# Two-layer max-aggregation GNN with residual layer norm in raw Bass: ordering the Vector and Scalar reads of the lookup bank

A Trainium2 kernel in raw Bass, reviewed for correctness before it was run.

## The reference

~~~python
import numpy as np
import jax
import jax.numpy as jnp
def _softmax(x, axis=-1):
    return jax.nn.softmax(x, axis=axis)
def _gelu(x):
    return jax.nn.gelu(x, approximate=True)
def _silu(x):
    return jax.nn.silu(x)
def _sigmoid(x):
    return jax.nn.sigmoid(x)
def _layernorm(x, axis=-1, eps=1e-05):
    m = jnp.mean(x, axis=axis, keepdims=True)
    v = jnp.var(x, axis=axis, keepdims=True)
    return (x - m) / jnp.sqrt(v + eps)
def _scatter_add(tgt, idx, src, axis=0):
    return tgt.at[idx].add(src)
def _segment_sum(src, seg, n):
    return jax.ops.segment_sum(src, seg, n)
kernel_name = 'mk_gnn_resnorm_d1_gnn_r64_7cd2ed'
def setup_inputs(seed: int=0):
    np.random.seed(seed)
    _w = jnp.asarray
    def _rec_inputs():
        import jax
        import jax.numpy as jnp
        _gk = jax.random.key(seed)
        x = -0.0001006 + 1 * jax.random.normal(jax.random.fold_in(_gk, 1), (100000, 96), jnp.float32)
        src = jax.random.randint(jax.random.fold_in(_gk, 2), (25000,), 0, 100000, jnp.int32)
        dst = jnp.minimum((100000 * jax.random.uniform(jax.random.fold_in(_gk, 3), (25000,)) ** 2.0).astype(jnp.int32), 99999)
        _o = jnp.argsort(dst, stable=True)
        src = src[_o]
        dst = dst[_o]
        edge_attr_32 = 0.000196303 + 1.00016 * jax.random.normal(jax.random.fold_in(_gk, 11), (25000, 32), jnp.float32)
        return (x, src, dst, edge_attr_32)
    x, src, dst, edge_attr_32 = _rec_inputs()
    def _L0_gnn_setup():
        import jax, jax.numpy as jnp
        import numpy as np
        N, E = (50000, 12500)
        DIN = DOUT = 96
        DE = 32
        def _egnn_conv(x, src, dst, edge_attr, W_msg, W_edge, W_root, b):
            msg = x[src] @ W_msg + edge_attr @ W_edge
            agg = jax.ops.segment_max(msg, dst, num_segments=x.shape[0])
            agg = jnp.where(jnp.isneginf(agg), 0.0, agg)
            return agg + x @ W_root + b
        key = jax.random.key(seed)
        ks = jax.random.split(key, 10)
        rn = lambda k, sh, sc: jax.random.normal(k, sh, jnp.float32) * sc
        return {'X': rn(ks[0], (N, DIN), 1.0), 'edge_index': jax.random.randint(ks[1], (2, E), 0, N, jnp.int32), 'edge_attr': rn(ks[2], (E, DE), 1.0), 'W1_msg': rn(ks[3], (DIN, DOUT), DIN ** (-0.5)), 'W1_edge': rn(ks[4], (DE, DOUT), DE ** (-0.5)), 'W1_root': rn(ks[5], (DIN, DOUT), DIN ** (-0.5)), 'b1': jnp.zeros((DOUT,), jnp.float32), 'W2_msg': rn(ks[6], (DOUT, DOUT), DOUT ** (-0.5)), 'W2_edge': rn(ks[7], (DE, DOUT), DE ** (-0.5)), 'W2_root': rn(ks[8], (DOUT, DOUT), DOUT ** (-0.5)), 'b2': jnp.zeros((DOUT,), jnp.float32)}
    _L0_gnn_all = _L0_gnn_setup()
    _L0_gnn_in = {k: v for k, v in _L0_gnn_all.items() if k in ('W1_msg', 'W1_edge', 'W1_root', 'b1', 'W2_msg', 'W2_edge', 'W2_root', 'b2')}
    del _L0_gnn_all
    return {'x': x, 'src': src, 'dst': dst, 'edge_attr_32': edge_attr_32, 'L0_gnn_W1_msg': _L0_gnn_in['W1_msg'], 'L0_gnn_W1_edge': _L0_gnn_in['W1_edge'], 'L0_gnn_W1_root': _L0_gnn_in['W1_root'], 'L0_gnn_b1': _L0_gnn_in['b1'], 'L0_gnn_W2_msg': _L0_gnn_in['W2_msg'], 'L0_gnn_W2_edge': _L0_gnn_in['W2_edge'], 'L0_gnn_W2_root': _L0_gnn_in['W2_root'], 'L0_gnn_b2': _L0_gnn_in['b2']}
def reference(x, src, dst, edge_attr_32, L0_gnn_W1_msg, L0_gnn_W1_edge, L0_gnn_W1_root, L0_gnn_b1, L0_gnn_W2_msg, L0_gnn_W2_edge, L0_gnn_W2_root, L0_gnn_b2):
    import jax
    import jax.numpy as jnp
    def _L0_gnn_ref(X, edge_index, edge_attr, W1_msg, W1_edge, W1_root, b1, W2_msg, W2_edge, W2_root, b2):
        import jax, jax.numpy as jnp
        import numpy as np
        N, E = (50000, 12500)
        DIN = DOUT = 96
        DE = 32
        def _egnn_conv(x, src, dst, edge_attr, W_msg, W_edge, W_root, b):
            msg = x[src] @ W_msg + edge_attr @ W_edge
            agg = jax.ops.segment_max(msg, dst, num_segments=x.shape[0])
            agg = jnp.where(jnp.isneginf(agg), 0.0, agg)
            return agg + x @ W_root + b
        src, dst = (edge_index[0], edge_index[1])
        c1 = jax.nn.leaky_relu(_egnn_conv(X, src, dst, edge_attr, W1_msg, W1_edge, W1_root, b1))
        c2 = jax.nn.leaky_relu(_egnn_conv(c1, src, dst, edge_attr, W2_msg, W2_edge, W2_root, b2))
        return c2
    edge_index = jnp.stack([src, dst])
    x = _layernorm(x + _L0_gnn_ref(x, edge_index, edge_attr_32, L0_gnn_W1_msg, L0_gnn_W1_edge, L0_gnn_W1_root, L0_gnn_b1, L0_gnn_W2_msg, L0_gnn_W2_edge, L0_gnn_W2_root, L0_gnn_b2), axis=-1)
    return x
_drawn_inputs = setup_inputs
def setup_inputs(seed=0):
    import zlib
    import numpy as np
    out = dict(_drawn_inputs(seed))
    spreads = {'L0_gnn_b1': (0.0, 0.1), 'L0_gnn_b2': (0.0, 0.1)}
    factors = {}
    for name, (base, spread) in spreads.items():
        noise = np.random.default_rng([zlib.crc32(name.encode()), seed]).standard_normal(out[name].shape)
        drawn = base * np.exp(spread * noise) if base else spread * noise
        out[name] = jnp.asarray(drawn.astype(out[name].dtype))
    for name, factor in factors.items():
        out[name] = (out[name] * factor).astype(out[name].dtype)
    return out
~~~

## The kernel before

This version failed with a data race:

~~~text
PsumBankConflict: PSUM bank conflict (core 0): Activation READ(p_look) and the earlier DVE READ(p_look) both use PSUM bank 7, partitions 0-31, and nothing orders them: the earlier instruction is DVE instruction #20 and engine Activation is only synchronized with DVE instructions through #15. Two engines may not access one 2048-byte PSUM bank within the same 32-partition quadrant at the same time, reads included and whether or not their bytes overlap (here partitions 0-127 on DVE and 0-127 on Activation): the bank is one single-ported RAM per partition and the hardware does not arbitrate. On trn2 the NEFF runs to completion and NRT reports TRAINIUM_NC_ERROR_TYPE_PSUM_COLLISION (NRT_EXEC_COMPLETED_WITH_ERR, code 1004), a colliding read can return corrupted data and a colliding Activation or DVE write is mostly dropped; measured for every pairing of a PE write, an Activation read or write and a DVE read or write in one block, clean across quadrants and across banks. Order the two with a semaphore wait, or put them on different banks. (neuron-cc's scheduler fences such pairs, in a pass concourse does not run; Tile serializes the accesses to each PSUM bank.)
Prior Instruction I-1943 : DVE TensorCopy out=[dt.float32@n_bk_set+1:[[196, 128], [1, 1]]] in=[dt.float32@p_look_set+393:[[512, 128], [1, 1]]]  update:S[le_counted]++1
[cut]
~~~

~~~python
from contextlib import ExitStack
import concourse.bass as bass
from concourse import mybir
N, E, D, DE = 100000, 25000, 96, 32
P = 128
Q = 4
GE = P * Q
G = -(-E // GE)
EP = G * GE
R = 8
CN = P * R
C = -(-(N + 1) // CN)
NP = C * CN
HR = R // 2
HN = CN // 2
BK = EP // P
FLT_MAX = 3.4028234663852886e38
SLOPE = 0.01
EPS = 1e-5
assert C == 2 * G and G % 2 == 1 and HN == GE and EP > E
ALU = mybir.AluOpType
ACT = mybir.ActivationFunctionType
F32 = mybir.dt.float32
I32 = mybir.dt.int32
class Step:
    def __init__(self, k, o):
        self.n = k * 2 + o
        self.par = o % 2
        self.turn = k + o // 2
    def past(self, d):
        return not isinstance(self.n, int) or self.n > d
def build(nc, xrows, xcols, ea_t, src_q, dst_q, dst_next_q, src_flat, dst_b, dst_prev_b, dst_shift_b,
          w1_msg, w1_edge, w1_root, b1, w2_msg, w2_edge, w2_root, b2, out):
    with ExitStack() as ctx:
        def sb(name, shape, dt=F32):
            return ctx.enter_context(nc.sbuf_tensor(name, shape, dt))
        def sem(name):
            return ctx.enter_context(nc.semaphore(name))
        def sem2(name):
            return [sem(name + "0"), sem(name + "1")]
        table1 = nc.dram_tensor("table1", [EP + 1, D], F32).ap()
        same_run = nc.dram_tensor("same_run", [EP], F32).ap()
        root_src = nc.dram_tensor("root_src", [G, D, GE], F32).ap()
        h1_dst = nc.dram_tensor("h1_dst", [G, D, GE], F32).ap()
        wm = [sb("wm1", [P, D]), sb("wm2", [P, D])]
        wr1 = sb("wr1", [D, D])
        wr2 = sb("wr2", [D + 1, D])
        b1c = sb("b1c", [D, 1])
        ident = sb("ident", [P, P])
        epsc = sb("epsc", [P, 1])
        zrow = sb("zrow", [1, D])
        srci = sb("srci", [P, G * Q], I32)
        dsti = sb("dsti", [P, G * Q], I32)
        dstn = sb("dstn", [P, G * Q], I32)
        srcf = sb("srcf", [P, G * Q])
        nsrcf = sb("nsrcf", [P, G * Q])
        outf = sb("outf", [P, G * Q])
        outi = sb("outi", [P, G * Q], I32)
        aggi = sb("aggi", [P, G * Q], I32)
        n_le = sb("n_le", [P, G * Q])
        n_sg = sb("n_sg", [P, G * Q])
        n_bk = sb("n_bk", [P, G * Q])
        dstb = sb("dstb", [P, BK], I32)
        dstp = sb("dstp", [P, BK], I32)
        dsts = sb("dsts", [P, BK], I32)
        pivot = sb("pivot", [P, 1])
        steps = sb("steps", [P, BK + 1])
        runs = sb("runs", [P, BK])
        idx_s = sb("idx_s", [P, 2, Q], I32)
        idx_d = sb("idx_d", [P, 2, Q], I32)
        idx_o = sb("idx_o", [P, 2, Q], I32)
        junk_v = sb("junk_v", [P, 2, BK])
        junk_a = sb("junk_a", [P, 2, BK])
        XT = sb("XT", [D, 2, CN])
        H1 = sb("H1", [D + 1, 2, HN])
        C2 = sb("C2", [P, 2, HR, D])
        Y = sb("Y", [P, 2, R, D])
        ST = sb("ST", [P, R, 6])
        MV = sb("MV", [P, 2, R, 2])
        SD = sb("SD", [P, 2, R])
        RS = sb("RS", [P, R])
        XG = sb("XG", [P, 2, Q, D])
        XD = sb("XD", [P, 2, Q, D])
        XS = sb("XS", [P, 2, GE])
        XDT = sb("XDT", [D, 2, GE])
        SB = sb("SB", [P, 2, GE], I32)
        GEQ = sb("GEQ", [P, 2, GE])
        RUN = sb("RUN", [D, 2, GE])
        SC = sb("SC", [D, 2, GE])
        RT = sb("RT", [D, 2, GE])
        HD = sb("HD", [D + 1, 2, GE])
        ROW = sb("ROW", [P, 2, Q, D])
        CE = sb("CE", [P, 2, Q, D])
        YE = sb("YE", [P, G * Q, D])
        STE = sb("STE", [P, Q, 6])
        MVE = sb("MVE", [P, 2, Q, 2])
        SDE = sb("SDE", [P, 2, Q])
        RSE = sb("RSE", [P, Q])
        OUTR = sb("OUTR", [P, 2, Q, D])
        def ps(name):
            return ctx.enter_context(nc.psum_tensor(name, [P, 512], F32))
        p_h1, p_c2, p_x = ps("p_h1"), ps("p_c2"), ps("p_x")
        p_src, p_dst, p_msg, p_row, p_look = ps("p_src"), ps("p_dst"), ps("p_msg"), ps("p_row"), ps("p_look")
        def turned(t):
            return t.rearrange("m (q p) -> m p q", q=Q)
        def in_order(t):
            return t.rearrange("m (p q) -> m p q", q=Q)
        def rows4(t):
            return t[:, 0:Q * D].rearrange("p (q f) -> p q f", q=Q)
        weights_in = sem("weights_in")
        index_in = sem("index_in")
        buckets_in = sem("buckets_in")
        xt_in = sem2("xt_in")
        ea_in = sem2("ea_in")
        run_in = sem2("run_in")
        srcs_in = sem2("srcs_in")
        root_in = sem2("root_in")
        hd_in = sem2("hd_in")
        xg_in = sem2("xg_in")
        xd_in = sem2("xd_in")
        runs_out = sem("runs_out")
        zero_out = sem("zero_out")
        row_out = sem2("row_out")
        root_out = sem2("root_out")
        hd_out = sem2("hd_out")
        y_out = sem2("y_out")
        xd_kept = sem2("xd_kept")
        staged = sem2("staged")
        scattered = sem2("scattered")
        const_set = sem("const_set")
        ident_set = sem("ident_set")
        prep = sem("prep")
        runs_set = sem("runs_set")
        look_set = sem("look_set")
        src_set = sem("src_set")
        outi_set = sem("outi_set")
        aggi_set = sem("aggi_set")
        idx_copied = sem("idx_copied")
        h1_mm = sem("h1_mm")
        h1_act = sem("h1_act")
        h1_leaky = sem("h1_leaky")
        x_turned = sem("x_turned")
        c2_mm = sem("c2_mm")
        c2_act = sem("c2_act")
        c2_leaky = sem("c2_leaky")
        y_sum = sem("y_sum")
        stats = sem("stats")
        mean_var = sem("mean_var")
        std = sem("std")
        rstd = sem("rstd")
        y_ready = sem("y_ready")
        src_turned = sem("src_turned")
        dst_turned = sem("dst_turned")
        xs_ready = sem("xs_ready")
        xdt_ready = sem("xdt_ready")
        msg_mm = sem("msg_mm")
        root_mm = sem("root_mm")
        rootd_mm = sem("rootd_mm")
        root_act = sem("root_act")
        geq_ready = sem("geq_ready")
        looked = sem("looked")
        le_counted = sem("le_counted")
        sg_counted = sem("sg_counted")
        scanned = sem("scanned")
        hd_sum = sem("hd_sum")
        hd_ready = sem("hd_ready")
        row_turned = sem("row_turned")
        row_ready = sem("row_ready")
        agg_sum = sem("agg_sum")
        c2e_mm = sem("c2e_mm")
        c2e_act = sem("c2e_act")
        c2e_leaky = sem("c2e_leaky")
        ye_sum = sem("ye_sum")
        stats_e = sem("stats_e")
        mean_var_e = sem("mean_var_e")
        std_e = sem("std_e")
        rstd_e = sem("rstd_e")
        ye_ready = sem("ye_ready")
        block = ctx.enter_context(nc.Block())
        def all_groups(eng, slot, first=0):
            slot(0, 0)
            slot(0, 1)
            with eng.Fori(1, G // 2) as k:
                slot(k, 0)
                slot(k, 1)
            slot(G // 2, 0)
        @block.sync
        def _(sp):
            sp.dma_start(srci[:], src_q).then_inc(index_in, 16)
            sp.dma_start(dsti[:], dst_q).then_inc(index_in, 16)
            sp.dma_start(dstn[:], dst_next_q).then_inc(index_in, 16)
            sp.dma_start(dstb[:], dst_b).then_inc(buckets_in, 16)
            sp.dma_start(dstp[:], dst_prev_b).then_inc(buckets_in, 16)
            sp.dma_start(dsts[:], dst_shift_b).then_inc(buckets_in, 16)
            sp.dma_start(wm[0][0:D, :], w1_msg).then_inc(weights_in, 16)
            sp.dma_start(wm[0][D:P, :], w1_edge).then_inc(weights_in, 16)
            sp.dma_start(wm[1][0:D, :], w2_msg).then_inc(weights_in, 16)
            sp.dma_start(wm[1][D:P, :], w2_edge).then_inc(weights_in, 16)
            sp.dma_start(wr1[:], w1_root).then_inc(weights_in, 16)
            sp.dma_start(wr2[0:D, :], w2_root).then_inc(weights_in, 16)
            sp.dma_start(wr2[D:D + 1, :], b2).then_inc(weights_in, 16)
            sp.dma_start(b1c[:], b1).then_inc(weights_in, 16)
            sp.wait_ge(const_set, 1)
            sp.dma_start(table1[EP:EP + 1, :], zrow[:]).then_inc(zero_out, 16)
            sp.wait_ge(runs_set, 1)
            sp.dma_start(same_run.rearrange("(b j) -> b j", b=P), runs[:]).then_inc(runs_out, 16)
            sp.wait_ge(runs_out, 16)
            def load_dense(c):
                if c.past(1):
                    sp.wait_ge(x_turned, c.n * 2 - 2)
                sp.dma_start(XT[:, c.par, :], xcols[:, bass.ds(c.n * CN, CN)]).then_inc(xt_in[c.par], 16)
            def load_edges(s, g):
                if s.past(1):
                    sp.wait_ge(msg_mm, s.n - 1)
                sp.dma_start(XS[D:P, s.par, :], ea_t[:, bass.ds(g.n * GE, GE)]).then_inc(ea_in[s.par], 16)
                if s.past(1):
                    sp.wait_ge(scanned, s.n - 1)
                sp.dma_start(RUN[:, s.par, :], same_run[bass.ds(g.n * GE, GE)].partition_broadcast(D))\
                  .then_inc(run_in[s.par], 16)
            def store_dense(c):
                sp.wait_ge(y_ready, c.n + 1)
                sp.dma_start(out[bass.ds(c.n * CN, CN), :].rearrange("(p r) f -> p (r f)", p=P),
                             Y[:, c.par, :, :].rearrange("p r f -> p (r f)")).then_inc(y_out[c.par], 16)
            def store_a(g):
                sp.wait_ge(xd_in[g.par], (g.turn + 1) * 16 * Q)
                sp.dma_start(YE[:, bass.ds(g.n * Q, Q), :].rearrange("p q f -> p (q f)"),
                             XD[:, g.par, :, :].rearrange("p q f -> p (q f)")).then_inc(xd_kept[g.par], 16)
                sp.wait_ge(root_act, g.n + 1)
                sp.dma_start(root_src[bass.ds(g.n, 1), :, :].rearrange("g d e -> d (g e)"),
                             RT[:, g.par, :]).then_inc(root_out[g.par], 16)
                sp.wait_ge(hd_ready, g.n + 1)
                sp.dma_start(h1_dst[bass.ds(g.n, 1), :, :].rearrange("g d e -> d (g e)"),
                             HD[0:D, g.par, :]).then_inc(hd_out[g.par], 16)
                sp.wait_ge(row_ready, g.n + 1)
                sp.dma_start(table1[bass.ds(g.n * GE, GE), :].rearrange("(p q) f -> p (q f)", p=P),
                             ROW[:, g.par, :, :].rearrange("p q f -> p (q f)")).then_inc(row_out[g.par], 16)
            def slot_a(k, o):
                s = Step(k, o)
                load_dense(s)
                load_edges(s, s)
                if s.past(1):
                    sp.wait_ge(geq_ready, s.n - 1)
                sp.dma_start(SB[:, s.par, :], src_flat[bass.ds(s.n * GE, GE)].partition_broadcast(P))\
                  .then_inc(srcs_in[s.par], 16)
                if s.past(0):
                    before = Step(k, o - 1)
                    store_a(before)
                    if before.past(0):
                        store_dense(Step(k, o - 2))
            all_groups(sp, slot_a)
            last = Step(G // 2, 0)
            store_a(last)
            for par, turns in ((0, G // 2 + 1), (1, G // 2)):
                sp.wait_ge(root_out[par], 16 * turns)
                sp.wait_ge(hd_out[par], 16 * turns)
            def slot_b(k, o):
                s, g = Step(k, o + G), Step(k, o)
                load_dense(s)
                load_edges(s, g)
                if g.past(1):
                    sp.wait_ge(agg_sum, g.n - 1)
                sp.dma_start(RT[:, g.par, :], root_src[bass.ds(g.n, 1), :, :].rearrange("g d e -> d (g e)"))\
                  .then_inc(root_in[g.par], 16)
                if g.past(1):
                    sp.wait_ge(c2e_mm, g.n - 1)
                sp.dma_start(HD[0:D, g.par, :], h1_dst[bass.ds(g.n, 1), :, :].rearrange("g d e -> d (g e)"))\
                  .then_inc(hd_in[g.par], 16)
                store_dense(Step(k, o + G - 2))
            all_groups(sp, slot_b)
            store_dense(Step(G - 1, 0))
            store_dense(Step(G - 1, 1))
            def slot_c(k, o):
                g = Step(k, o)
                sp.wait_ge(ye_ready, g.n + 1)
                if g.past(1):
                    sp.wait_ge(scattered[g.par], g.turn * 16 * Q)
                sp.dma_start(OUTR[:, g.par, :, :].rearrange("p q f -> p (q f)"),
                             YE[:, bass.ds(g.n * Q, Q), :].rearrange("p q f -> p (q f)")).then_inc(staged[g.par], 16)
            all_groups(sp, slot_c)
            for par in (0, 1):
                sp.wait_ge(y_out[par], 16 * G)
        @block.gpsimd
        def _(pool):
            tick_pool = pool.alloc_register("tick_pool")
            pool.reg_mov(tick_pool, 0)
            pool.memset(zrow[:], 0.0).then_inc(const_set, 1)
            pool.memset(epsc[:], EPS).then_inc(ident_set, 1)
            pool.memset(ident[:], 0.0).then_inc(ident_set, 1)
            pool.wait_ge(ident_set, 2)
            pool.affine_select(out=ident[:], in_=ident[:], compare_op=ALU.not_equal, fill=1.0, base=0,
                               pattern=[[-1, P]], channel_multiplier=1).then_inc(ident_set, 1)
            pool.wait_ge(index_in, 48)
            def gather(to, rows, idx, par, bound, done):
                for q in range(Q):
                    pool.indirect_dma_start(
                        out=to[:, par, q, :], out_offset=None, in_=rows,
                        in_offset=bass.IndirectOffsetOnAxis(ap=idx[:, par, q:q + 1], axis=0),
                        bounds_check=bound, oob_is_err=False).then_inc(done[par], 16)
            def slot_a(k, o):
                g = Step(k, o)
                if g.past(1):
                    pool.wait_ge(xg_in[g.par], g.turn * 16 * Q)
                    pool.wait_ge(xd_in[g.par], g.turn * 16 * Q)
                pool.tensor_copy(idx_s[:, g.par, :], srci[:, bass.ds(g.n * Q, Q)]).then_inc(idx_copied, 1)
                pool.tensor_copy(idx_d[:, g.par, :], dsti[:, bass.ds(g.n * Q, Q)]).then_inc(idx_copied, 1)
                if g.past(1):
                    pool.wait_ge(src_turned, g.n - 1)
                pool.wait_ge(idx_copied, g.n * 2 + 2)
                pool.reg_add(tick_pool, tick_pool, 1)
                gather(XG, xrows, idx_s, g.par, NP - 1, xg_in)
                if g.past(1):
                    pool.wait_ge(xd_kept[g.par], g.turn * 16)
                    pool.wait_ge(dst_turned, g.n - 1)
                pool.reg_add(tick_pool, tick_pool, 1)
                gather(XD, xrows, idx_d, g.par, NP - 1, xd_in)
            all_groups(pool, slot_a)
            for par, turns in ((0, G // 2 + 1), (1, G // 2)):
                pool.wait_ge(row_out[par], 16 * turns)
            pool.wait_ge(zero_out, 16)
            pool.wait_ge(aggi_set, 1)
            def slot_b(k, o):
                s, g = Step(k, o + G), Step(k, o)
                pool.wait_ge(xg_in[s.par], s.turn * 16 * Q)
                pool.tensor_copy(idx_s[:, s.par, :], aggi[:, bass.ds(g.n * Q, Q)]).then_inc(idx_copied, 1)
                pool.wait_ge(idx_copied, g.n + 2 * G + 1)
                pool.wait_ge(src_turned, s.n - 1)
                pool.reg_add(tick_pool, tick_pool, 1)
                gather(XG, table1, idx_s, s.par, EP, xg_in)
            all_groups(pool, slot_b)
            for par in (0, 1):
                pool.wait_ge(y_out[par], 16 * G)
            pool.wait_ge(outi_set, 1)
            def slot_c(k, o):
                g = Step(k, o)
                if g.past(1):
                    pool.wait_ge(scattered[g.par], g.turn * 16 * Q)
                pool.tensor_copy(idx_o[:, g.par, :], outi[:, bass.ds(g.n * Q, Q)]).then_inc(idx_copied, 1)
                pool.wait_ge(idx_copied, g.n + 3 * G + 1)
                pool.wait_ge(staged[g.par], (g.turn + 1) * 16)
                pool.reg_add(tick_pool, tick_pool, 1)
                for q in range(Q):
                    pool.indirect_dma_start(
                        out=out, out_offset=bass.IndirectOffsetOnAxis(ap=idx_o[:, g.par, q:q + 1], axis=0),
                        in_=OUTR[:, g.par, q, :], in_offset=None,
                        bounds_check=NP - 1, oob_is_err=False).then_inc(scattered[g.par], 16)
            all_groups(pool, slot_c)
            for par, turns in ((0, G // 2 + 1), (1, G // 2)):
                pool.wait_ge(scattered[par], 16 * Q * turns)
        @block.tensor
        def _(pe):
            pe.wait_ge(weights_in, 128)
            pe.wait_ge(ident_set, 3)
            def h1_half(c, h):
                if h == 0:
                    pe.wait_ge(xt_in[c.par], (c.turn + 1) * 16)
                if c.past(0) or h:
                    pe.wait_ge(h1_act, c.n * 2 + h)
                pe.matmul(p_h1[0:D, :], wr1[:], XT[:, c.par, h * HN:(h + 1) * HN], start=True, stop=True)\
                  .then_inc(h1_mm, 1)
            def c2_half(c, h):
                if c.past(0) or h:
                    pe.wait_ge(y_sum, c.n * 2 + h)
                for r in range(HR):
                    last = pe.transpose(p_x[:, r * D:(r + 1) * D],
                                        XT[:, c.par, h * HN + r * P:h * HN + (r + 1) * P], ident[0:D, 0:D])
                last.then_inc(x_turned, 1)
                pe.wait_ge(h1_leaky, c.n * 2 + h + 1)
                if c.past(0) or h:
                    pe.wait_ge(c2_leaky, c.n * 2 + h)
                for r in range(HR):
                    last = pe.matmul(p_c2[:, r * D:(r + 1) * D], H1[:, h, r * P:(r + 1) * P], wr2[:],
                                     start=True, stop=True)
                last.then_inc(c2_mm, 1)
            def look_up(g, j):
                if g.past(0) or j:
                    pe.wait_ge(le_counted, g.n * 2 + j)
                    pe.wait_ge(sg_counted, g.n * 2 + j)
                for i in range(2):
                    q = 2 * j + i
                    last = pe.matmul(p_look[:, i * (BK + 1):(i + 1) * (BK + 1)], GEQ[:, g.par, q::Q], steps[:],
                                     start=True, stop=True)
                last.then_inc(looked, 1)
            def turn_group(src, par, to, done):
                for q in range(Q):
                    last = pe.transpose(to[0:D, q * P:(q + 1) * P], src[:, par, q, :], ident[:])
                last.then_inc(done, 1)
            def slot_a(k, o):
                g = Step(k, o)
                pe.wait_ge(xg_in[g.par], (g.turn + 1) * 16 * Q)
                if g.past(0):
                    pe.wait_ge(root_act, g.n)
                turn_group(XG, g.par, p_src, src_turned)
                pe.wait_ge(xd_in[g.par], (g.turn + 1) * 16 * Q)
                if g.past(0):
                    pe.wait_ge(hd_sum, g.n)
                turn_group(XD, g.par, p_dst, dst_turned)
                h1_half(g, 0)
                pe.wait_ge(geq_ready, g.n + 1)
                pe.wait_ge(look_set, 1)
                look_up(g, 0)
                pe.wait_ge(xs_ready, g.n + 1)
                pe.wait_ge(ea_in[g.par], (g.turn + 1) * 16)
                if g.past(0):
                    pe.wait_ge(scanned, g.n)
                pe.matmul(p_msg[0:D, :], wm[0][:], XS[:, g.par, :], start=True, stop=True).then_inc(msg_mm, 1)
                pe.matmul(p_src[0:D, :], wr1[:], XS[0:D, g.par, :], start=True, stop=True).then_inc(root_mm, 1)
                pe.wait_ge(xdt_ready, g.n + 1)
                pe.matmul(p_dst[0:D, :], wr1[:], XDT[:, g.par, :], start=True, stop=True).then_inc(rootd_mm, 1)
                c2_half(g, 0)
                h1_half(g, 1)
                look_up(g, 1)
                pe.wait_ge(scanned, g.n + 1)
                if g.past(0):
                    pe.wait_ge(row_ready, g.n)
                for q in range(Q):
                    last = pe.transpose(p_row[:, q * D:(q + 1) * D], SC[:, g.par, q::Q], ident[0:D, 0:D])
                last.then_inc(row_turned, 1)
                c2_half(g, 1)
            all_groups(pe, slot_a)
            pe.wait_ge(root_act, G)
            pe.wait_ge(row_ready, G)
            def slot_b(k, o):
                s, g = Step(k, o + G), Step(k, o)
                pe.wait_ge(xg_in[s.par], (s.turn + 1) * 16 * Q)
                if g.past(0):
                    pe.wait_ge(agg_sum, g.n)
                turn_group(XG, s.par, p_src, src_turned)
                h1_half(s, 0)
                c2_half(s, 0)
                pe.wait_ge(xs_ready, s.n + 1)
                pe.wait_ge(ea_in[s.par], (s.turn + 1) * 16)
                pe.wait_ge(scanned, s.n)
                pe.matmul(p_msg[0:D, :], wm[1][:], XS[:, s.par, :], start=True, stop=True).then_inc(msg_mm, 1)
                h1_half(s, 1)
                c2_half(s, 1)
                pe.wait_ge(scanned, s.n + 1)
                pe.wait_ge(hd_in[g.par], (g.turn + 1) * 16)
                if g.past(0):
                    pe.wait_ge(c2e_leaky, g.n)
                for q in range(Q):
                    to = p_row[:, q * D:(q + 1) * D]
                    pe.matmul(to, HD[:, g.par, q * P:(q + 1) * P], wr2[:], start=True, stop=False)
                    last = pe.matmul(to, SC[:, s.par, q::Q], ident[0:D, 0:D], start=False, stop=True)
                last.then_inc(c2e_mm, 1)
            all_groups(pe, slot_b)
        @block.scalar
        def _(act):
            act.wait_ge(weights_in, 128)
            act.wait_ge(ident_set, 3)
            act.wait_ge(src_set, 1)
            def h1_half(c, h):
                act.wait_ge(h1_mm, c.n * 2 + h + 1)
                if c.past(0):
                    act.wait_ge(c2_mm, c.n * 2 + h - 1)
                act.activation(H1[0:D, h, :], p_h1[0:D, :], ACT.Identity, bias=b1c[:]).then_inc(h1_act, 1)
            def c2_half(c, h):
                act.wait_ge(c2_mm, c.n * 2 + h + 1)
                if c.past(0):
                    act.wait_ge(y_sum, c.n * 2 + h - 1)
                act.activation(C2[:, h, :, :], rows4(p_c2), ACT.Copy, scale=SLOPE).then_inc(c2_act, 1)
            def std_of(c):
                act.wait_ge(mean_var, c.n + 1)
                if c.past(1):
                    act.wait_ge(rstd, c.n - 1)
                act.activation(SD[:, c.par, :], MV[:, c.par, :, 1], ACT.Sqrt, bias=epsc[:]).then_inc(std, 1)
            def signs(g, j):
                act.wait_ge(looked, g.n * 2 + j + 1)
                for i in range(2):
                    t = g.n * Q + 2 * j + i
                    last = act.activation(junk_a[:, i, :], p_look[:, i * (BK + 1):i * (BK + 1) + BK], ACT.Sign,
                                          bias=nsrcf[:, bass.ds(t, 1)], accum_out=n_sg[:, bass.ds(t, 1)])
                last.then_inc(sg_counted, 1)
            def slot_a(k, o):
                g = Step(k, o)
                act.wait_ge(src_turned, g.n + 1)
                if g.past(1):
                    act.wait_ge(root_mm, g.n - 1)
                act.activation(in_order(XS[0:D, g.par, :]), turned(p_src[0:D, :]), ACT.Copy).then_inc(xs_ready, 1)
                act.wait_ge(dst_turned, g.n + 1)
                if g.past(1):
                    act.wait_ge(rootd_mm, g.n - 1)
                act.activation(XDT[:, g.par, :], p_dst[0:D, :], ACT.Copy).then_inc(xdt_ready, 1)
                h1_half(g, 0)
                if g.past(0):
                    std_of(Step(k, o - 1))
                signs(g, 0)
                act.wait_ge(root_mm, g.n + 1)
                if g.past(1):
                    act.wait_ge(root_out[g.par], g.turn * 16)
                act.activation(RT[:, g.par, :], p_src[0:D, :], ACT.Identity, bias=b1c[:]).then_inc(root_act, 1)
                c2_half(g, 0)
                h1_half(g, 1)
                signs(g, 1)
                act.wait_ge(row_turned, g.n + 1)
                if g.past(1):
                    act.wait_ge(row_out[g.par], g.turn * 16)
                act.activation(ROW[:, g.par, :, :], rows4(p_row), ACT.Copy).then_inc(row_ready, 1)
                c2_half(g, 1)
            all_groups(act, slot_a)
            def std_e_of(g):
                act.wait_ge(mean_var_e, g.n + 1)
                if g.past(1):
                    act.wait_ge(rstd_e, g.n - 1)
                act.activation(SDE[:, g.par, :], MVE[:, g.par, :, 1], ACT.Sqrt, bias=epsc[:]).then_inc(std_e, 1)
            def slot_b(k, o):
                s, g = Step(k, o + G), Step(k, o)
                h1_half(s, 0)
                std_of(Step(k, o + G - 1))
                if g.past(0):
                    std_e_of(Step(k, o - 1))
                c2_half(s, 0)
                h1_half(s, 1)
                c2_half(s, 1)
                act.wait_ge(c2e_mm, g.n + 1)
                if g.past(1):
                    act.wait_ge(ye_sum, g.n - 1)
                act.activation(CE[:, g.par, :, :], rows4(p_row), ACT.Copy, scale=SLOPE).then_inc(c2e_act, 1)
            all_groups(act, slot_b)
            std_of(Step(G - 1, 1))
            std_e_of(Step(G // 2, 0))
        @block.vector
        def _(dve):
            tick_dve = dve.alloc_register("tick_dve")
            dve.reg_mov(tick_dve, 0)
            chained = [0]
            def chain(ins):
                chained[0] += 1
                ins.then_inc(prep, 1)
                dve.wait_ge(prep, chained[0])
            dve.wait_ge(buckets_in, 48)
            chain(dve.tensor_tensor(runs[:], dstb[:], dstp[:], ALU.is_equal))
            chain(dve.tensor_scalar(runs[:], runs[:], 2.0, -1.0, ALU.mult, ALU.add))
            dve.tensor_scalar(runs[:], runs[:], FLT_MAX, None, ALU.mult).then_inc(runs_set, 1)
            dve.wait_ge(index_in, 48)
            dve.tensor_copy(srcf[:], srci[:])
            dve.tensor_scalar(nsrcf[:], srci[:], -1.0, None, ALU.mult).then_inc(src_set, 1)
            chain(dve.tensor_copy(pivot[:], dstb[:, 0:1]))
            chain(dve.memset(pivot[0:1, :], -1.0))
            chain(dve.tensor_tensor(steps[:, 0:BK], dstb[:], dsts[:], ALU.subtract))
            chain(dve.memset(steps[:, BK:BK + 1], float(BK)))
            dve.memset(steps[0:1, BK:BK + 1], 0.0).then_inc(look_set, 1)
            chain(dve.tensor_tensor(outf[:], dsti[:], dstn[:], ALU.is_equal))
            dve.scalar_tensor_tensor(out=outi[:], in0=outf[:], scalar=float(1 << 20), in1=dsti[:],
                                     op0=ALU.mult, op1=ALU.add).then_inc(outi_set, 1)
            dve.memset(H1[D:D + 1, :, :], 1.0)
            chain(dve.memset(HD[D:D + 1, :, :], 1.0))
            def leaky(t):
                return dve.scalar_tensor_tensor(out=t, in0=t, scalar=SLOPE, in1=t, op0=ALU.mult, op1=ALU.max)
            def h1_half(c, h):
                dve.wait_ge(h1_act, c.n * 2 + h + 1)
                leaky(H1[0:D, h, :]).then_inc(h1_leaky, 1)
            def c2_half(c, h):
                dve.wait_ge(c2_act, c.n * 2 + h + 1)
                dve.tensor_tensor(C2[:, h, :, :], rows4(p_c2), C2[:, h, :, :], ALU.max).then_inc(c2_leaky, 1)
            def y_half(c, h):
                dve.wait_ge(c2_leaky, c.n * 2 + h + 1)
                dve.wait_ge(x_turned, c.n * 2 + h + 1)
                if h == 0 and c.past(1):
                    dve.wait_ge(y_out[c.par], c.turn * 16)
                dve.tensor_tensor(Y[:, c.par, h * HR:(h + 1) * HR, :], rows4(p_x), C2[:, h, :, :], ALU.add)\
                   .then_inc(y_sum, 1)
            def stats_of(c):
                if c.past(0):
                    dve.wait_ge(mean_var, c.n)
                dve.wait_ge(y_sum, c.n * 2 + 2)
                dve.reg_add(tick_dve, tick_dve, 1)
                for r in range(R):
                    last = dve.bn_stats(ST[:, r, :], Y[:, c.par, r, :])
                last.then_inc(stats, 1)
                dve.wait_ge(stats, c.n + 1)
                dve.reg_add(tick_dve, tick_dve, 1)
                for r in range(R):
                    last = dve.bn_aggr(MV[:, c.par, r, :], ST[:, r, :])
                last.then_inc(mean_var, 1)
            def normalise(c):
                dve.wait_ge(std, c.n + 1)
                dve.reciprocal(RS[:], SD[:, c.par, :]).then_inc(rstd, 1)
                dve.wait_ge(rstd, c.n + 1)
                for r in range(R):
                    y = Y[:, c.par, r, :]
                    last = dve.tensor_scalar(y, y, MV[:, c.par, r, 0:1], RS[:, r:r + 1], ALU.subtract, ALU.mult)
                last.then_inc(y_ready, 1)
            def counts(g, j):
                dve.wait_ge(looked, g.n * 2 + j + 1)
                for i in range(2):
                    t = g.n * Q + 2 * j + i
                    at = i * (BK + 1)
                    dve.tensor_scalar(junk_v[:, i, :], p_look[:, at:at + BK], srcf[:, bass.ds(t, 1)], 0.0, ALU.is_le,
                                      ALU.add, accum_out=n_le[:, bass.ds(t, 1)])
                    last = dve.tensor_copy(n_bk[:, bass.ds(t, 1)], p_look[:, at + BK:at + BK + 1])
                last.then_inc(le_counted, 1)
            def scan(s, first):
                dve.wait_ge(msg_mm, s.n + 1)
                dve.wait_ge(run_in[s.par], (s.turn + 1) * 16)
                start = -FLT_MAX if first else SC[:, 1 - s.par, GE - 1:GE]
                if s.past(0):
                    dve.wait_ge(scanned, s.n)
                dve.tensor_tensor_scan(SC[:, s.par, :], RUN[:, s.par, :], p_msg[0:D, :], start, ALU.min, ALU.max)\
                   .then_inc(scanned, 1)
            def slot_a(k, o):
                g = Step(k, o)
                dve.wait_ge(srcs_in[g.par], (g.turn + 1) * 16)
                if g.past(1):
                    dve.wait_ge(looked, g.n * 2 - 2)
                dve.tensor_scalar(GEQ[:, g.par, :], SB[:, g.par, :], pivot[:], None, ALU.is_ge)\
                   .then_inc(geq_ready, 1)
                h1_half(g, 0)
                counts(g, 0)
                if g.past(1):
                    dve.wait_ge(row_turned, g.n - 1)
                scan(g, isinstance(g.n, int) and g.n == 0)
                c2_half(g, 0)
                y_half(g, 0)
                dve.wait_ge(rootd_mm, g.n + 1)
                dve.wait_ge(scanned, g.n + 1)
                if g.past(1):
                    dve.wait_ge(hd_out[g.par], g.turn * 16)
                dve.scalar_tensor_tensor(
                    out=HD[0:D, g.par, :].rearrange("m (q p) -> m q p", q=Q),
                    in0=p_dst[0:D, :].rearrange("m (q p) -> m q p", q=Q), scalar=b1c[:],
                    in1=SC[:, g.par, :].rearrange("m (p q) -> m q p", q=Q),
                    op0=ALU.add, op1=ALU.add).then_inc(hd_sum, 1)
                h1_half(g, 1)
                counts(g, 1)
                dve.wait_ge(hd_sum, g.n + 1)
                leaky(HD[0:D, g.par, :]).then_inc(hd_ready, 1)
                c2_half(g, 1)
                if g.past(0):
                    normalise(Step(k, o - 1))
                y_half(g, 1)
                stats_of(g)
            all_groups(dve, slot_a)
            dve.wait_ge(sg_counted, 2 * G)
            dve.wait_ge(le_counted, 2 * G)
            found, last = outf, srcf
            chain(dve.scalar_tensor_tensor(out=found[:], in0=n_le[:], scalar=2.0, in1=n_sg[:], op0=ALU.mult, op1=ALU.add))
            chain(dve.tensor_scalar(found[:], found[:], float(BK), None, ALU.is_gt))
            chain(dve.tensor_tensor(last[:], n_le[:], n_bk[:], ALU.add))
            chain(dve.tensor_scalar(last[:], last[:], float(-1 - EP), None, ALU.add))
            chain(dve.tensor_tensor(last[:], last[:], found[:], ALU.mult))
            dve.tensor_scalar(aggi[:], last[:], float(EP), None, ALU.add).then_inc(aggi_set, 1)
            for par, turns in ((0, G // 2 + 1), (1, G // 2)):
                dve.wait_ge(xd_kept[par], 16 * turns)
            dve.wait_ge(root_mm, G)
            dve.wait_ge(row_turned, G)
            def ye(g):
                return YE[:, bass.ds(g.n * Q, Q), :]
            def normalise_e(g):
                dve.wait_ge(std_e, g.n + 1)
                dve.reciprocal(RSE[:], SDE[:, g.par, :]).then_inc(rstd_e, 1)
                dve.wait_ge(rstd_e, g.n + 1)
                for q in range(Q):
                    y = YE[:, bass.ds(g.n * Q + q, 1), :]
                    last = dve.tensor_scalar(y, y, MVE[:, g.par, q, 0:1], RSE[:, q:q + 1], ALU.subtract, ALU.mult)
                last.then_inc(ye_ready, 1)
            def leaky_e(g):
                dve.wait_ge(c2e_act, g.n + 1)
                dve.tensor_tensor(CE[:, g.par, :, :], rows4(p_row), CE[:, g.par, :, :], ALU.max)\
                   .then_inc(c2e_leaky, 1)
            def sum_e(g):
                dve.wait_ge(c2e_leaky, g.n + 1)
                dve.tensor_tensor(ye(g), ye(g), CE[:, g.par, :, :], ALU.add).then_inc(ye_sum, 1)
                if g.past(0):
                    dve.wait_ge(mean_var_e, g.n)
                dve.wait_ge(ye_sum, g.n + 1)
                dve.reg_add(tick_dve, tick_dve, 1)
                for q in range(Q):
                    last = dve.bn_stats(STE[:, q, :], YE[:, bass.ds(g.n * Q + q, 1), :])
                last.then_inc(stats_e, 1)
                dve.wait_ge(stats_e, g.n + 1)
                dve.reg_add(tick_dve, tick_dve, 1)
                for q in range(Q):
                    last = dve.bn_aggr(MVE[:, g.par, q, :], STE[:, q, :])
                last.then_inc(mean_var_e, 1)
            def slot_b(k, o):
                s, g = Step(k, o + G), Step(k, o)
                dve.wait_ge(src_turned, s.n + 1)
                dve.wait_ge(root_in[g.par], (g.turn + 1) * 16)
                dve.wait_ge(msg_mm, s.n - 1)
                dve.tensor_tensor(in_order(XS[0:D, s.par, :]), turned(p_src[0:D, :]), in_order(RT[:, g.par, :]),
                                  ALU.add).then_inc(agg_sum, 1)
                h1_half(s, 0)
                dve.wait_ge(agg_sum, g.n + 1)
                leaky(XS[0:D, s.par, :]).then_inc(xs_ready, 1)
                c2_half(s, 0)
                if g.past(1):
                    normalise_e(Step(k, o - 2))
                y_half(s, 0)
                h1_half(s, 1)
                if g.past(1):
                    dve.wait_ge(c2e_mm, g.n - 1)
                scan(s, isinstance(g.n, int) and g.n == 0)
                c2_half(s, 1)
                normalise(Step(k, o + G - 1))
                y_half(s, 1)
                if g.past(0):
                    leaky_e(Step(k, o - 1))
                stats_of(s)
                if g.past(0):
                    sum_e(Step(k, o - 1))
            all_groups(dve, slot_b)
            normalise(Step(G - 1, 1))
            normalise_e(Step(G // 2 - 1, 1))
            leaky_e(Step(G // 2, 0))
            sum_e(Step(G // 2, 0))
            normalise_e(Step(G // 2, 0))
def kernel(x, src, dst, edge_attr_32, L0_gnn_W1_msg, L0_gnn_W1_edge, L0_gnn_W1_root, L0_gnn_b1,
           L0_gnn_W2_msg, L0_gnn_W2_edge, L0_gnn_W2_root, L0_gnn_b2):
    import numpy as np
    import concourse.bacc as bacc
    from concourse.bass_utils import run_bass_kernel_spmd as run
    x, src, dst, ea = (np.asarray(a) for a in (x, src, dst, edge_attr_32))
    xrows = np.zeros((NP, D), x.dtype)
    xrows[:N] = x
    xcols = xrows.reshape(C, P, 2, HR, D).transpose(4, 0, 2, 3, 1).reshape(D, NP)
    ea_t = np.zeros((DE, EP), ea.dtype)
    ea_t[:, :E] = ea.T
    src_p = np.zeros(EP, src.dtype)
    src_p[:E] = src
    dst_p = np.full(EP + 1, N, dst.dtype)
    dst_p[:E] = dst
    dst_p[EP] = N + 1
    before = np.concatenate([np.full(1, -1, dst.dtype), dst_p[:EP - 1]])
    def by_group(a):
        return a.reshape(G, P, Q).transpose(1, 0, 2).reshape(P, G * Q)
    buckets = dst_p[:EP].reshape(P, BK)
    shifted = np.concatenate([np.zeros((1, BK), dst.dtype), buckets[:-1]])
    arrays = {
        "xrows": xrows, "xcols": xcols, "ea_t": ea_t,
        "src_q": by_group(src_p), "dst_q": by_group(dst_p[:EP]), "dst_next_q": by_group(dst_p[1:]),
        "src_flat": src_p, "dst_b": buckets, "dst_prev_b": before.reshape(P, BK), "dst_shift_b": shifted,
        "w1_msg": L0_gnn_W1_msg, "w1_edge": L0_gnn_W1_edge, "w1_root": L0_gnn_W1_root,
        "b1": np.asarray(L0_gnn_b1).reshape(D, 1),
        "w2_msg": L0_gnn_W2_msg, "w2_edge": L0_gnn_W2_edge, "w2_root": L0_gnn_W2_root,
        "b2": np.asarray(L0_gnn_b2).reshape(1, D),
    }
    nc = bacc.Bacc("TRN2", target_bir_lowering=False, num_devices=1)
    sent, args = {}, []
    for name, a in arrays.items():
        a = np.ascontiguousarray(a)
        sent[f"in_{name}"] = a
        args.append(nc.dram_tensor(f"in_{name}", a.shape, mybir.dt.from_np(a.dtype), kind="ExternalInput").ap())
    out = nc.dram_tensor("out_rows", (NP, D), F32, kind="ExternalOutput").ap()
    build(nc, *args, out)
    r = run(nc, [sent], core_ids=[0])
    return r.results[0]["out_rows"][:N]
~~~

## The change

The kernel interleaves a dense pass over all node rows with two passes over the sorted edges, and finally scatters the corrected destination rows over the dense result. To find each source's last incoming edge, PE writes bucket values into `p_look`. The Scalar engine sums their signs and the Vector engine counts those not above the source. The change makes `counts` on the Vector engine wait for `sg_counted` of the same half, so the Scalar engine reads the bank first, the Vector engine second, and PE refills it after both.

~~~diff
--- before.py
+++ after.py
@@ -581,8 +581,9 @@
                     last = dve.tensor_scalar(y, y, MV[:, c.par, r, 0:1], RS[:, r:r + 1], ALU.subtract, ALU.mult)
                 last.then_inc(y_ready, 1)
             def counts(g, j):
                 dve.wait_ge(looked, g.n * 2 + j + 1)
+                dve.wait_ge(sg_counted, g.n * 2 + j + 1)
                 for i in range(2):
                     t = g.n * Q + 2 * j + i
                     at = i * (BK + 1)
                     dve.tensor_scalar(junk_v[:, i, :], p_look[:, at:at + BK], srcf[:, bass.ds(t, 1)], 0.0, ALU.is_le,
~~~

## The check

The check is the build for the chip, then a run in the instruction-level simulator with its race detector on. The run must end, and the outputs must be finite and agree with the reference within bounds. The ways it can end:

A. it passes
B. a data race: two accesses to the same memory (SBUF, PSUM or DRAM) that nothing orders, a PSUM bank conflict among them
C. a semaphore race: a wait that different increments can meet, or an increment or clear that is not ordered with a wait and can change what the wait sees
D. deadlock or hang: instructions wait on each other for ever, whether the build finds the cycle, the simulator stops, or the run times out
E. NaN or inf turns up in an output or on the way
F. wrong values: finite, but they differ from the reference by more than the check allows
G. a read of memory that was never written or still holds another tile's data, or an access out of bounds
H. the build refuses the kernel: no space, an operand or instruction that the hardware rules do not allow, or a check of the builder such as low-precision accumulation
I. the chip stops the program with an error

## The review, before the run

**The changed bank, `p_look`.**
- PE's `look_up(g, j)` waits for `le_counted` and `sg_counted` at 2g+j. ACT's `signs` waits for `looked` at 2g+j+1. DVE's `counts` now also waits for `sg_counted` at 2g+j+1.
- The order is therefore PE, ACT, DVE, PE, and the reported read/read conflict is closed. The PSUM page of the Trainium skill counts two engines' reads of one bank and quadrant as a collision, so the wait is needed.
- The new wait adds no cycle. Before `signs(g, 0)` ACT needs only `mean_var` from slot g-1. Before `signs(g, 1)` it needs `c2_mm` and `h1_mm` of slot g, and these depend on DVE's `h1_half(g, 0)`, which precedes `counts`.

**Other PSUM banks.**
- `p_c2`: PE, ACT (`c2_act`), DVE (`c2_leaky`), PE. Safe.
- `p_src`: transposes, `xs_ready`, root matmul, `root_act`. In the second pass `agg_sum` guards it, after `pe.wait_ge(root_act, G)`. Safe.
- `p_dst`: `xdt_ready`, `rootd_mm`, `hd_sum`. Safe.
- `p_row`: `row_ready`, then `c2e_act` and `c2e_leaky`. Safe.
- `p_h1`, `p_x` and `p_msg` each have one reader, and PE waits for it.

**SBUF and DRAM reuse in the first pass.**
- XT, XS, RUN, SB, XG and XD reloads wait for the consumer two steps back.
- RT, HD, ROW and Y wait for their stores at `turn * 16`.
- Four gathers share one semaphore, but every wait asks for a full 64 per turn.
- `table1`, `root_src`, `h1_dst` and `out` are read or overwritten only after the full store counts.

**Indices and numerics.**
- G = 49, C = 98, BK = 196. Two lookups take 394 of 512 columns.
- 2·n_le + n_sg equals BK plus the number of equal entries, so `is_gt` BK means found.
- The `(p q)` and `(q p)` orders agree between XS, RT, SC, HD and ROW. Run masks are ±FLT_MAX, so the scan stays finite. Padding edges reach only row N, which is cut off.

**Second edge pass: the place that deserves the least trust.** The earlier version stopped in the first group, so the relative order of ACT and DVE in `slot_b` is not vouched for by that run. Take `slot_b(0, 1)`, where g.n = 1 and s.n = 50.
- ACT runs `h1_half(s, 0)`, then `std_of(Step(k, o + G - 1))`, then `std_e_of(Step(k, o - 1))`, and only then `c2_half(s, 0)`.
- `std_e_of` for edge group 0 executes `act.wait_ge(mean_var_e, g.n + 1)`, that is `mean_var_e` >= 1.
- The only increment of `mean_var_e` is in `sum_e`. DVE skips it in `slot_b(0, 0)` because `g.past(0)` is false. It calls `sum_e(Step(k, o - 1))` for group 0 as the last line of `slot_b(0, 1)`.
- To get there DVE must pass `c2_half(s, 0)`, which waits for `c2_act` >= 2·50 + 1 = 101.
- `c2_act` is incremented only by ACT's `c2_half`. Dense steps 0 to 49 give 100. The 101st comes after the `std_e_of` on which ACT stands.

ACT waits for DVE's end of the slot, while DVE waits for ACT's middle of the same slot. Each engine's stream is in order, so neither moves. PE, SP and Pool then run out of ready work.

The dense counterpart does not have this problem: `stats_of(s)` closes slot s and `std_of(s)` runs in slot s+1. `sum_e(g-1)` was placed one slot later without moving `std_e_of`. The added wait neither causes nor cures this.

No race was found in the first pass that would stop the run earlier.

Chances: A 4%, B 5%, C 2%, D 84%, E 1%, F 2%, G 1%, H 1%, I 0%.
Forecast: D.

## The result

The version deadlocked.

~~~text
DeadlockException: Deadlock detected!
simulate(): machine quiescent with 15 timeline(s) still parked — deadlock:
  core 0 I-1299: parked on DeviceAcquire { device: Engine { engine: PE, component: WAIT_STAGE }, role: OTHER, parts: DeviceParts { mask: 65535, mode: 0 } }
  core 0 I-1299: parked on SemWait { wait: SyncWait { sync_type: semaphore, id: 151, ant_name: Some("y_sum"), wait_mode: sem_ge_imm, wait_value: Some(101), wait_reg: None }, receive_overhead_ns: 29 }
  core 0 I-1300: parked on DeviceAcquire { device: Engine { engine: PE, component: WAIT_STAGE }, role: OTHER, parts: DeviceParts { mask: 65535, mode: 0 } }
  core 0 I-1301: parked on DeviceAcquire { device: Engine { engine: PE, component: WAIT_STAGE }, role: OTHER, parts: DeviceParts { mask: 65535, mode: 0 } }
  core 0 I-1302: parked on DeviceAcquire { device: Engine { engine: PE, component: WAIT_STAGE }, role: OTHER, parts: DeviceParts { mask: 65535, mode: 0 } }
  core 0 I-1304: parked on DeviceAcquire { device: Engine { engine: PE, component: WAIT_STAGE }, role: OTHER, parts: DeviceParts { mask: 65535, mode: 0 } }
  core 0 I-1786: parked on SemWait { wait: SyncWait { sync_type: semaphore, id: 180, ant_name: Some("mean_var_e"), wait_mode: sem_ge_imm, wait_value: Some(1), wait_reg: None }, receive_overhead_ns: 8 }
  core 0 I-1788: parked on DeviceAcquire { device: Engine { engine: Activation, component: WAIT_STAGE }, role: OTHER, parts: DeviceParts { mask: 65535, mode: 0 } }
  core 0 I-2479: parked on SemWait { wait: SyncWait { sync_type: semaphore, id: 149, ant_name: Some("c2_act"), wait_mode: sem_ge_imm, wait_value: Some(101), wait_reg: None }, receive_overhead_ns: 7 }
  core 0 I-2482: parked on DeviceAcquire { device: Engine { engine: DVE, component: WAIT_STAGE }, role: OTHER, parts: DeviceParts { mask: 65535, mode: 0 } }
  core 0 I-3016: parked on SemWait { wait: SyncWait { sync_type: semaphore, id: 156, ant_name: Some("y_ready"), wait_mode: sem_ge_reg, wait_value: None, wait_reg: Some("SP_tmp_287") }, receive_overhead_ns: 0 }
  core 0 I-700: parked on SemWait { wait: SyncWait { sync_type: semaphore, id: 157, ant_name: Some("src_turned"), wait_mode: sem_ge_reg, wait_value: None, wait_reg: Some("Pool_tmp_695") }, receive_overhead_ns: 8 }
  Core 0: DVE waits for ACT, ACT waits for DVE.
  The program has branches, so an instruction said to be still to come may never run.
[cut]
~~~

## The repair

A later version passed the same check. Against the failing version:

~~~diff
--- before.py
+++ after.py
@@ -27,8 +27,9 @@
         self.n = k * 2 + o
         self.par = o % 2
         self.turn = k + o // 2
+        self.least = o + 2 * (k if isinstance(k, int) else 1)
     def past(self, d):
-        return not isinstance(self.n, int) or self.n > d
+        return self.least > d
 def build(nc, xrows, xcols, ea_t, src_q, dst_q, dst_next_q, src_flat, dst_b, dst_prev_b, dst_shift_b,
           w1_msg, w1_edge, w1_root, b1, w2_msg, w2_edge, w2_root, b2, out):
     with ExitStack() as ctx:
@@ -506,8 +507,8 @@
                 s, g = Step(k, o + G), Step(k, o)
                 h1_half(s, 0)
                 std_of(Step(k, o + G - 1))
-                if g.past(0):
-                    std_e_of(Step(k, o - 1))
+                if g.past(1):
+                    std_e_of(Step(k, o - 2))
                 c2_half(s, 0)
                 h1_half(s, 1)
                 c2_half(s, 1)
@@ -517,6 +518,7 @@
                 act.activation(CE[:, g.par, :, :], rows4(p_row), ACT.Copy, scale=SLOPE).then_inc(c2e_act, 1)
             all_groups(act, slot_b)
             std_of(Step(G - 1, 1))
+            std_e_of(Step(G // 2 - 1, 1))
             std_e_of(Step(G // 2, 0))
         @block.vector
         def _(dve):
~~~

## Which parts matter

Each of these was run through the same check:

- only the part of the repair at lines 30 to 31 (from `def past(self, d):`) of the failing version: deadlocked, as before
- only the part of the repair at lines 520 to 520 (from `std_e_of(Step(G // 2, 0))`) of the failing version: deadlocked, as before
- the repair without its part at lines 509 to 510 (from `if g.past(0):`) of the failing version: deadlocked, as before
- the repair without its part at lines 520 to 520 (from `std_e_of(Step(G // 2, 0))`) of the failing version: deadlocked, as before

## Why

**The cycle.** In the failing version ACT's `slot_b` runs `h1_half(s, 0)`, then `std_of(Step(k, o + G - 1))`, then `if g.past(0): std_e_of(Step(k, o - 1))`, and only then `c2_half(s, 0)`. DVE's `slot_b` reaches `c2_half(s, 0)` in the middle and ends with `if g.past(0): sum_e(Step(k, o - 1))`. Both treat edge group g-1 in slot g.

With G = 49, the first slot in which both run is `slot_b(0, 1)`, where g.n = 1 and s.n = 50. It is unrolled, which fits the `sem_ge_imm` waits in the message.

- ACT comes to `act.wait_ge(mean_var_e, g.n + 1)` for group 0, so it needs 1. `mean_var_e` is raised only in `sum_e`. `slot_b(0, 0)` skips that call, because `g.past(0)` is false there. The first raise is therefore the last thing DVE does in `slot_b(0, 1)`.
- DVE comes to `dve.wait_ge(c2_act, c.n * 2 + h + 1)` with c.n = 50 and h = 0, so it needs 101. Dense steps 0 to 49 gave 100. The 101st comes from ACT's `c2_half(s, 0)`, which stands after ACT's blocked wait.

The tool shows these two waits: `mean_var_e` with value 1 and `c2_act` with value 101. It says "DVE waits for ACT, ACT waits for DVE." PE is a bystander: its `y_sum` wait of 101 is `c2_half` of step 50, second half. That wait needs DVE's `y_half(s, 0)`, which follows DVE's blocked wait.

**The change under review.** The line `dve.wait_ge(sg_counted, g.n * 2 + j + 1)` has no part in this. It stands in the first pass, and the repair leaves it in place. This run got past the first pass without the bank conflict. The version before has the same `slot_b` lines but stopped earlier, so that run could not show the deadlock.

**The repair.** One edit breaks the cycle, a second keeps that move from making another in the tail, and the runs confirm that both are needed.

- Lines 509 to 510 become `if g.past(1):` and `std_e_of(Step(k, o - 2))`. In slot g ACT now waits for `sum_e(g-2)`, which DVE finished at the end of slot g-1. Without this edit the kernel deadlocked.
- The move leaves one group over. The last slot, g = 48, handles group 46, and the tail handled only 48. `std_e_of(Step(G // 2 - 1, 1))` adds group 47. Without it, by counting, ACT would wait in the tail for `mean_var_e` 49, which `sum_e` of group 48 raises. DVE's `normalise_e` of group 47 stands before that `sum_e` and waits for `std_e` 48, while ACT has given only 47. That run did deadlock; the place is counted from the code, since its message is not printed.

This is a cure: the order is changed, and every group still gets its root.

**The `past` edit.** Alone it left the deadlock. With integer `k` it gives the same answers as before. Inside the loop, the old form would make `std_e_of(Step(k, -2))` wait for `rstd_e` at 2·1 - 2 - 1 = -1 in the first trip. The new form drops that wait throughout the loop. The order still holds: `mean_var_e` for group n is raised at the end of DVE's slot n+1, after `normalise_e` of group n-2. No run omits only this edit, so the evidence does not settle whether it was needed.

## On a chip

The two engines would wait on each other on a chip as well, because each runs its stream in order and the semaphore counts come from the code. The hang-debugging page of the Trainium skill names an unsatisfiable set of semaphore waits as a cause of a kernel hang, and the execute would end in a timeout; no chip run is shown.

## The review in hindsight

The review was right, and the message repeats its two numbers. The deciding step was to place both streams of `slot_b(0, 1)` side by side: ACT's `std_e_of` before its `c2_half(s, 0)`, and DVE's `sum_e` after its `c2_half(s, 0)`. Counting `c2_act` as 100 after steps 0 to 49 closed the case. Noting that the earlier run had stopped before this code kept the second pass under suspicion.

Two sentences claim more than they checked. "Before `signs(g, 0)` ACT needs only `mean_var` from slot g-1" leaves out `looked`, which depends on `geq_ready` from DVE in the same slot. For `signs(g, 1)`, `looked` further depends on `le_counted` from `counts(g, 0)`. Both are raised on DVE before the `counts` call in question, so the conclusion that the added wait makes no cycle stands.

The remark that "`sum_e(g-1)` was placed one slot later without moving `std_e_of`" tells a history that nothing printed shows. Only the resulting order is in the code.

## What to carry to other kernels

When two engines hand work back and forth in a software pipeline, write both streams for one slot next to each other. For each wait, check that the matching increment does not stand behind a wait on something the waiter does later in the same slot. When a stage is moved back one slot, count the groups in the epilogue too: here the move without the extra tail call still deadlocked. A run that stopped early on one fault says nothing about the phases it never reached.
